# Placement of the FFN weight-word size reductions in the VectorE schedule of the attention loop

A Trainium2 kernel in raw Bass, reviewed for correctness before it was run.

## The reference

~~~python
import numpy as np
import jax
import jax.numpy as jnp
def _softmax(x, axis=-1):
    return jax.nn.softmax(x, axis=axis)
def _gelu(x):
    return jax.nn.gelu(x, approximate=True)
def _silu(x):
    return jax.nn.silu(x)
def _sigmoid(x):
    return jax.nn.sigmoid(x)
def _layernorm(x, axis=-1, eps=1e-05):
    m = jnp.mean(x, axis=axis, keepdims=True)
    v = jnp.var(x, axis=axis, keepdims=True)
    return (x - m) / jnp.sqrt(v + eps)
def _scatter_add(tgt, idx, src, axis=0):
    return tgt.at[idx].add(src)
def _segment_sum(src, seg, n):
    return jax.ops.segment_sum(src, seg, n)
kernel_name = 'mk_adaln_d1_jaxref_r2_f84720'
def setup_inputs(seed: int=0):
    np.random.seed(seed)
    _w = jnp.asarray
    def _L0_attn_setup():
        import jax, jax.numpy as jnp
        import numpy as np
        EPS_FEAT = 1.0 + 0.0001
        EPS_DEN = 1e-06
        def _linear_attention(x, W_qkv, b_qkv, W_out, b_out, num_heads=16):
            B, L, D = x.shape
            H = num_heads
            E = D // H
            qkv = x @ W_qkv + b_qkv
            q, k, v = jnp.split(qkv, 3, axis=-1)
            q = q.reshape(B, L, H, E)
            k = k.reshape(B, L, H, E)
            v = v.reshape(B, L, H, E)
            q = jax.nn.elu(q * E ** (-0.5)) + EPS_FEAT
            k = jax.nn.elu(k) + EPS_FEAT
            qL = jnp.moveaxis(q, 1, 0)
            kL = jnp.moveaxis(k, 1, 0)
            vL = jnp.moveaxis(v, 1, 0)
            kv0 = jnp.zeros((B, H, E, E), dtype=x.dtype)
            ks0 = jnp.zeros((B, H, E), dtype=x.dtype)
            def step(carry, qkv_t):
                kv_s, k_s = carry
                q_t, k_t, v_t = qkv_t
                kv_s = kv_s + jnp.einsum('bhe,bhf->bhef', k_t, v_t)
                k_s = k_s + k_t
                num = jnp.einsum('bhe,bhef->bhf', q_t, kv_s)
                den = jnp.einsum('bhe,bhe->bh', q_t, k_s)[..., None] + EPS_DEN
                return ((kv_s, k_s), num / den)
            _, out = jax.lax.scan(step, (kv0, ks0), (qL, kL, vL))
            out = jnp.moveaxis(out, 0, 1).reshape(B, L, D)
            return out @ W_out + b_out
        key = jax.random.key(seed)
        k1, k2, k3 = jax.random.split(key, 3)
        B, L, D = (4, 2048, 512)
        x = jax.random.normal(k1, (B, L, D), dtype=jnp.float32)
        W_qkv = jax.random.normal(k2, (D, 3 * D), dtype=jnp.float32) / np.sqrt(D)
        b_qkv = jnp.zeros((3 * D,), dtype=jnp.float32)
        W_out = jax.random.normal(k3, (D, D), dtype=jnp.float32) / np.sqrt(D)
        b_out = jnp.zeros((D,), dtype=jnp.float32)
        return {'x': x, 'W_qkv': W_qkv, 'b_qkv': b_qkv, 'W_out': W_out, 'b_out': b_out}
    _L0_attn_in = _L0_attn_setup()
    def _L0_ffn_setup():
        import jax, jax.numpy as jnp
        import numpy as np
        DIM = 512
        HIDDEN = 1536
        SCALE = 1.0 / 127.0
        def _dequant(w_int, dtype):
            return w_int.astype(dtype) * jnp.asarray(SCALE, dtype)
        key = jax.random.key(seed)
        k_x, k_g, k_u, k_d = jax.random.split(key, 4)
        x = jax.random.normal(k_x, (4, 1024, DIM), dtype=jnp.float32)
        w_gate = jax.random.randint(k_g, (HIDDEN, DIM), -127, 128, dtype=jnp.int32)
        w_up = jax.random.randint(k_u, (HIDDEN, DIM), -127, 128, dtype=jnp.int32)
        w_down = jax.random.randint(k_d, (DIM, HIDDEN), -127, 128, dtype=jnp.int32)
        return {'x': x, 'w_gate': w_gate, 'w_up': w_up, 'w_down': w_down}
    _L0_ffn_in = _L0_ffn_setup()
    _L0_c = _w((lambda *s: np.random.randn(*s).astype(np.float32) * 0.05)(1, 512))
    _L0_wmod = _w((lambda *s: np.random.randn(*s).astype(np.float32) * 0.05)(512, 6 * 512) * 512 ** (-0.5))
    _d = {'L0_attn_x': _L0_attn_in['x'], 'L0_attn_W_qkv': _L0_attn_in['W_qkv'], 'L0_attn_b_qkv': _L0_attn_in['b_qkv'], 'L0_attn_W_out': _L0_attn_in['W_out'], 'L0_attn_b_out': _L0_attn_in['b_out'], 'L0_ffn_w_gate': _L0_ffn_in['w_gate'], 'L0_ffn_w_up': _L0_ffn_in['w_up'], 'L0_ffn_w_down': _L0_ffn_in['w_down'], 'L0_c': _L0_c, 'L0_wmod': _L0_wmod}
    _x0 = _d['L0_attn_x']
    _d['L0_attn_x'] = jax.random.normal(jax.random.fold_in(jax.random.key(seed), 1), (1, 8192, 512), dtype=_x0.dtype)
    del _x0
    return _d
def reference(L0_attn_x, L0_attn_W_qkv, L0_attn_b_qkv, L0_attn_W_out, L0_attn_b_out, L0_ffn_w_gate, L0_ffn_w_up, L0_ffn_w_down, L0_c, L0_wmod):
    def _L0_attn_ref(x, W_qkv, b_qkv, W_out, b_out):
        import jax, jax.numpy as jnp
        import numpy as np
        EPS_FEAT = 1.0 + 0.0001
        EPS_DEN = 1e-06
        def _linear_attention(x, W_qkv, b_qkv, W_out, b_out, num_heads=16):
            B, L, D = x.shape
            H = num_heads
            E = D // H
            qkv = x @ W_qkv + b_qkv
            q, k, v = jnp.split(qkv, 3, axis=-1)
            q = q.reshape(B, L, H, E)
            k = k.reshape(B, L, H, E)
            v = v.reshape(B, L, H, E)
            q = jax.nn.elu(q * E ** (-0.5)) + EPS_FEAT
            k = jax.nn.elu(k) + EPS_FEAT
            qL = jnp.moveaxis(q, 1, 0)
            kL = jnp.moveaxis(k, 1, 0)
            vL = jnp.moveaxis(v, 1, 0)
            kv0 = jnp.zeros((B, H, E, E), dtype=x.dtype)
            ks0 = jnp.zeros((B, H, E), dtype=x.dtype)
            def step(carry, qkv_t):
                kv_s, k_s = carry
                q_t, k_t, v_t = qkv_t
                kv_s = kv_s + jnp.einsum('bhe,bhf->bhef', k_t, v_t)
                k_s = k_s + k_t
                num = jnp.einsum('bhe,bhef->bhf', q_t, kv_s)
                den = jnp.einsum('bhe,bhe->bh', q_t, k_s)[..., None] + EPS_DEN
                return ((kv_s, k_s), num / den)
            _, out = jax.lax.scan(step, (kv0, ks0), (qL, kL, vL))
            out = jnp.moveaxis(out, 0, 1).reshape(B, L, D)
            return out @ W_out + b_out
        return _linear_attention(x, W_qkv, b_qkv, W_out, b_out)
    def _L0_ffn_ref(x, w_gate, w_up, w_down):
        import jax, jax.numpy as jnp
        import numpy as np
        DIM = 512
        HIDDEN = 1536
        SCALE = 1.0 / 127.0
        def _dequant(w_int, dtype):
            return w_int.astype(dtype) * jnp.asarray(SCALE, dtype)
        wg = _dequant(w_gate, x.dtype)
        wu = _dequant(w_up, x.dtype)
        wd = _dequant(w_down, x.dtype)
        gate = jnp.einsum('bsd,hd->bsh', x, wg)
        up = jnp.einsum('bsd,hd->bsh', x, wu)
        h = jax.nn.silu(gate) * up
        return jnp.einsum('bsh,dh->bsd', h, wd)
    x = L0_attn_x
    mod = (_silu(L0_c) @ L0_wmod).reshape(L0_c.shape[0], 6, 1, -1)
    sa, ca, ga, sb, cb, gb = (mod[:, 0], mod[:, 1], mod[:, 2], mod[:, 3], mod[:, 4], mod[:, 5])
    ga = (2 * (ga >= 0) - 1) * jnp.maximum(jnp.abs(ga), 0.25)
    gb = (2 * (gb >= 0) - 1) * jnp.maximum(jnp.abs(gb), 0.25)
    h = _layernorm(x, axis=-1) * (1 + ca) + sa
    x = x + ga * _L0_attn_ref(h, L0_attn_W_qkv, L0_attn_b_qkv, L0_attn_W_out, L0_attn_b_out)
    h = _layernorm(x, axis=-1) * (1 + cb) + sb
    x = x + gb * _L0_ffn_ref(h, L0_ffn_w_gate, L0_ffn_w_up, L0_ffn_w_down)
    return x
_drawn_inputs = setup_inputs
def setup_inputs(seed=0):
    import zlib
    import numpy as np
    out = dict(_drawn_inputs(seed))
    spreads = {'L0_attn_b_qkv': (0.0, 0.1), 'L0_attn_b_out': (0.0, 0.1)}
    factors = {'L0_attn_W_qkv': 4.855}
    for name, (base, spread) in spreads.items():
        noise = np.random.default_rng([zlib.crc32(name.encode()), seed]).standard_normal(out[name].shape)
        drawn = base * np.exp(spread * noise) if base else spread * noise
        out[name] = jnp.asarray(drawn.astype(out[name].dtype))
    for name, factor in factors.items():
        out[name] = (out[name] * factor).astype(out[name].dtype)
    return out
~~~

## The kernel before

This version passed the check below.

Parts that the change does not touch are left out, as marked.

~~~python
from collections import namedtuple
from contextlib import ExitStack
import numpy as np
import concourse.bass as bass
from concourse import mybir
F32 = mybir.dt.float32
F32R = mybir.dt.float32r
I32 = mybir.dt.int32
ALU = mybir.AluOpType
ACT = mybir.ActivationFunctionType
AX = mybir.AxisListType
P = 128
L = 8192
D = 512
HID = 1536
E = 32
C = D // P
HB = HID // P
HPC = P // E
GT = 4
GN = GT * P
NG = L // GN
UNITS = 3 * C
FT = 2 * GT
FG = L // (FT * P)
EPS_LN = 1e-5
EPS_FEAT = 1e-4
EPS_DEN = 1e-6
Q_SCALE = float(E) ** -0.5
EXACT = 1024.0
SA, CA, SB, CB = range(4)
A11, A12, A22, A21, S2, S4, S1, S3 = range(8)
B11, B21, T1, T4, T2, B22, T3 = range(7)
SA_MOD, CA_MOD, GA_MOD, SB_MOD, CB_MOD, GB_MOD = range(6)
W_SCALE = float(np.float32(1.0 / 127.0))
Programs = namedtuple("Programs", "sync gpsimd scalar vector tensor")
Signals = namedtuple("Signals", "wide_ready wd_in xt_ps xf_ready a_ready y_gated y_ready y_out xr_ready state_ready op_ready pj_ready part_out b_ready sum_made b_high")
Shared = namedtuple("Shared", "xg xf h_hi h_lo ring b_hi b_lo full wd silu_sum saved gate h y x_res gb_row pairs sums dn")
Turned = namedtuple("Turned", "kt qt v r_den probs prod k_block k_sum a_hi a_lo")
Later = namedtuple("Later", "wd h_hi h_lo y_rows full")
MOVE = 16
# ... lines 42 to 52 left out
def build(nc, x, w_qkv, b_qkv, b_cols, w_out, b_out, c_vec, c_row, w_mod, w_mod_t, ffn_words, out):
    top = ExitStack()
    with top:
        def sem(name):
            return top.enter_context(nc.semaphore(name))
        def sbuf(stack, name, shape, dt=F32):
            return stack.enter_context(nc.sbuf_tensor(name, shape, dt))
        def psum(stack, name, shape):
            return stack.enter_context(nc.psum_tensor(name, shape, F32))
        x_mid = nc.dram_tensor("x_mid", (L, D), F32, kind="Internal").ap()
        k_dram = nc.dram_tensor("k_dram", (P, D), F32, kind="Internal").ap()
        gb_dram = nc.dram_tensor("gb_dram", (1, D), F32, kind="Internal").ap()
        downs = nc.dram_tensor("downs", (HB, P, D), F32, kind="Internal").ap()
        parts = nc.dram_tensor("parts", (HB, P, 8, 2, P), F32, kind="Internal").ap()
# ... lines 67 to 80 left out
        xt_hi, xt_lo = [None, None], [None, None]
        kt, qt, v, r_den = [None, None], [None, None], [None, None], [None, None]
        for i in range(2):
            xt_hi[i] = sbuf(top, f"xt_hi{i}", [P, C, GN], F32R)
            xt_lo[i] = sbuf(top, f"xt_lo{i}", [P, C, GN], F32R)
        for i in range(2):
            kt[i] = sbuf(top, f"kt{i}", [P, C, GN])
            qt[i] = sbuf(top, f"qt{i}", [P, C, GN])
            v[i] = sbuf(top, f"v{i}", [P, GT, D])
        r_den[1] = sbuf(top, "r_den1", [P, C, GN])
        probs = sbuf(top, "probs", [P, HPC, C * P])
        prod = sbuf(top, "prod", [P, 2, GN])
# ... lines 93 to 95 left out
        a_lo = sbuf(top, "a_lo", [P, D], F32R)
        r_den[0] = sbuf(top, "r_den0", [P, C, GN])
        turned = Turned(kt, qt, v, r_den, probs, prod, k_block, k_sum, a_hi, a_lo)
        later = Later(wd, h_hi, h_lo, y_rows, full)
        ga_row = sbuf(top, "ga_row", [P, D])
# ... lines 101 to 153 left out
def attention(nc, s, sem, sbuf, psum, ident, gb_dram, mod_col, half_neg, w_hi, w_lo, xt_hi, xt_lo, ga_row,
              gabo_row, bv_row, qk_bias, qk_neg, causal, den, den_eps, r_tok, c_col, norm, turned, later, wide, x, w_qkv, b_qkv,
              b_cols, w_out, b_out, c_vec, c_row, w_mod, w_mod_t, ffn_words, x_mid, k_dram, parts, downs):
    WQ, WK, WV, WO = 0, D, 2 * D, 3 * D
    xg, stats, mean_var, var_eps, rstd, x_in, ln_chain, var_ready, rstd_ready, xn_ready = norm
    z_exp = sbuf(s, "z_exp", [P, 2, GN])
    z_relu = sbuf(s, "z_relu", [P, 2, GN])
    kt, qt, v, r_den, probs, prod, k_block, k_sum, a_hi, a_lo = turned
    xf = sbuf(s, "xf", [P, 2, GN])
    k_past = sbuf(s, "k_past", [P, C])
    kv_diag = sbuf(s, "kv_diag", [P, C, P])
    k_tok = [sbuf(s, "k_tok", [P, D]), r_den[1][:, 0, :]]
    a_t = sbuf(s, "a_t", [P, D])
    x_res = sbuf(s, "x_res", [P, 2, D])
# ... lines 168 to 177 left out
    y_bank, turn_bank, x_bank = sc[:, 0, :], sc[:, 1, :], sc[:, 3, :]
    r_heads = r_den[0][:, 0, :]
    init_done, dve_passed = sem("init_done"), sem("dve_passed")
    xr_in, y_out = [sem(f"xr_in{i}") for i in range(2)], [sem(f"y_out{i}") for i in range(2)]
# ... lines 182 to 190 left out
    wd_in = [sem(f"wd_in{i}") for i in range(3)]
    unit_in, down_in, down_float, down_out = [sem(f"unit_in{i}") for i in range(2)], sem("down_in"), sem("down_float"), sem("down_out")
    unit_float, unit_made = [sem(f"unit_float{i}") for i in range(2)], sem("unit_made")
    part_out, made_out = [sem(f"part_out{i}") for i in range(2)], [sem(f"made_out{i}") for i in range(2)]
# ... lines 195 to 222 left out
    shared = Shared([xg[:, t, :] for t in range(GT)] + [z[:, i, :] for z in (z_exp, z_relu) for i in range(2)],
                    [xf[:, 0, :], xf[:, 1, :], r_den[0][:, 0, :], r_den[0][:, 1, :]],
                    [later.h_hi[:, j, :] for j in range(HB)], [later.h_lo[:, j, :] for j in range(HB)],
                    (blocks, filled), b_hi, b_lo, x_full, [later.wd[:, j, :] for j in range(HB)],
                    [r_den[0][:, 2, :], r_den[0][:, 3, :], bv_row[:, :]], [k_tok[0][:, :], flat_diag],
                    [k_sum[:, 1, :], gabo_row[:, :]], [later.y_rows[:, i, :] for i in range(2)], [a_t[:, :], y[:, :]],
                    [x_res[:, 0, :], x_res[:, 1, :], full[14], full[15]], ga_row,
                    [sc[:, 2, :], sc[:, 3, :]], [pj[:, 0, :], pj[:, 1, :]],
                    [num[:, :], sc[:, 0, :], sc[:, 1, :], state[:, :]])
    raw_qk = [buf[:, :, :].rearrange("p c n -> p (c n)").rearrange("p (k n) -> p k n", k=2) for buf in (kt[1], qt[1])]
    raw_v, raw_o = v[1], r_den[1]
    wt_sa, wt_ca, wt_sb, wt_cb = kt[0], qt[0], v[0], r_den[0]
    wm_late = (kt[1], qt[1])
    late_bank = tuple(sc[:, i, :] for i in range(2))
# ... lines 237 to 253 left out
    def sync(sp, first_loads):
# ... lines 255 to 279 left out
        def load_units(g, parity):
            wait(sp, a_ready, g * GT)
            for k in range(2):
                sp.dma_start(r_den[1 - parity][:, 2 + k, :].bitcast(I32), ffn_words[bass.ds(g * 2 + (k - 4), 1), :, :]
                             .rearrange("a p n -> (a p) n")).then_inc(unit_in[k], 16)
            sp.dma_start(r_den[1 - parity][:, 1, :].bitcast(I32), ffn_words[bass.ds(g + (2 * HB - 2), 1), :, :]
                         .rearrange("a p n -> (a p) n")).then_inc(down_in, 16)
        def store_parts(g, parity, k):
            wait(sp, unit_float[k], g - 1)
            sp.dma_start(parts[bass.ds(g + (-2), 1), :, 0:4, k, :].rearrange("a p o n -> (a p) o n"),
                         r_den[1 - parity][:, 2 + k, :].rearrange("p (o n) -> p o n", o=4)).then_inc(part_out[k], 16)
        def store_down(g, parity):
            wait(sp, down_float, g - 1)
            sp.dma_start(downs[bass.ds(g + (-2), 1), :, :].rearrange("a p n -> (a p) n"),
                         r_den[1 - parity][:, 1, :]).then_inc(down_out, 16)
        def store_made(g, parity, k):
            wait(sp, unit_made, g * 8 + (4 * k - 12))
            sp.dma_start(parts[bass.ds(g + (-2), 1), :, 4:8, k, :].rearrange("a p o n -> (a p) o n"),
                         r_den[1 - parity][:, 2 + k, :].rearrange("p (o n) -> p o n", o=4)).then_inc(made_out[k], 16)
        def load_turned(i, m, to):
            sp.dma_start(to[:, :, :], w_mod_t[m * D:(m + 1) * D, :].rearrange("(c p) k -> p c k", p=P)).then_inc(wt_in[i], 16)
# ... lines 301 to 365 left out
    def gpsimd(pool, low):
# ... lines 367 to 388 left out
        def make_parts(g, parity, k):
            wait(pool, part_out[k], g * 16 + (-16))
            made = g * 8 + (4 * k - 16)
            a11, a12, a22, a21 = (r_den[1 - parity][:, 2 + k, i * P:(i + 1) * P] for i in range(4))
            pool.tensor_tensor(out=a22, in0=a21, in1=a22, op=ALU.add).then_inc(unit_made, 1)
            pool.tensor_tensor(out=a21, in0=a11, in1=a21, op=ALU.subtract).then_inc(unit_made, 1)
# ... lines 395 to 444 left out
        def group(g, parity):
            ahead = not isinstance(g, int) or g + 1 < NG
            two_ahead = not isinstance(g, int) or g + 2 <= NG
            n = g + 1
            other = 1 - parity
            last = isinstance(g, int) and g == NG - 1
            last_bias(g, 0)
# ... lines 452 to 458 left out
            if ahead:
                q_times_sum(n, other, 0)
            last_bias(g, 1)
            if two_ahead or last:
                rstd_of(g + 2)
            if ahead:
                q_times_sum(n, other, 1)
            last_residual(g, 1)
            if not last:
# ... lines 468 to 471 left out
            if ahead:
                q_times_sum(n, other, 2)
            last_residual(g, 2)
            if not last:
                a_low(g * GT + 2)
            if ahead:
                q_times_sum(n, other, 3)
            last_bias(g, 3)
            if not isinstance(g, int):
# ... lines 481 to 490 left out
    def scalar(act, high):
# ... lines 492 to 529 left out
        def unit_to_float(g, parity, k):
            wait(act, most_ready, g * 3 + (2 * k - 4))
            buf = r_den[1 - parity][:, 2 + k, :]
            act.activation(buf, buf.bitcast(I32), ACT.Copy).then_inc(unit_float[k], 1)
        def down_to_float(g, parity):
            wait(act, most_ready, g * 3 + (-3))
            buf = r_den[1 - parity][:, 1, :]
            act.activation(buf, buf.bitcast(I32), ACT.Copy).then_inc(down_float, 1)
        def high_part(raw_w, i, at, hi_done, k):
# ... lines 539 to 576 left out
        def ahead_of_last(g, parity):
            n = g + 1
            other = 1 - parity
            looped = not isinstance(g, int)
            exp_relu(n, 0)
            exp_relu(n, 1)
# ... lines 583 to 588 left out
            a_high(g * GT + 1)
            if looped:
                unit_to_float(g, parity, 0)
                down_to_float(g, parity)
# ... lines 593 to 596 left out
            exp_relu(n, 7)
            if looped:
                act.wait_ge(down_out, g * 16 + (-16))
            xt_full(g + 2, 1, x_bank)
            xt_high(g + 2, parity, 1)
            state_out(g * GT + 2)
            a_high(g * GT + 2)
            if looped:
                unit_to_float(g, parity, 1)
            xt_full(g + 2, 2, x_bank)
            xt_high(g + 2, parity, 2)
            if looped:
                act.wait_ge(made_out[0], g * 16 + (-16))
            xt_full(g + 2, 3, x_bank)
            if looped:
                act.wait_ge(made_out[1], g * 16 + (-16))
            xt_high(g + 2, parity, 3)
# ... lines 614 to 630 left out
                high(0, op, 0)
            evacuate(NG + 1, 2, sc[:, 1, :])
            evacuate(NG + 1, 3, sc[:, 3, :])
            high(0, T1, 1)
            high(0, B22, 1)
            a_high(g * GT + 3)
        groups(act, 2, NG - 2, group)
    def vector(dve, sum_of, low):
        def norm_stats(g, tiles=range(GT)):
            wait(dve, x_in, 16 * (g + 1))
            for t in tiles:
                ins = dve.bn_stats(stats[:, t, :], xg[:, t, :])
            if tiles[-1] == GT - 1:
                ins.then_inc(ln_chain, 1)
        def norm_var(g):
            wait(dve, ln_chain, 2 * g + 1)
            wait(dve, xn_ready, g)
            if not isinstance(g, int):
                dve.sem_inc(dve_passed, 1)
            for t in range(GT):
                ins = dve.bn_aggr(mean_var[:, t, :], stats[:, t, :])
            ins.then_inc(ln_chain, 1)
            wait(dve, ln_chain, 2 * g + 2)
            dve.tensor_scalar(var_eps[:, 0:GT], mean_var[:, 0:GT, 1], EPS_LN, None, ALU.add).then_inc(var_ready, 1)
        def norm_x(g, tiles=range(GT)):
            wait(dve, rstd_ready, g + 1)
            for t in tiles:
                ins = dve.tensor_scalar(xg[:, t, :], xg[:, t, :], mean_var[:, t, 0:1], rstd[:, t:t + 1],
                                        ALU.subtract, ALU.mult)
            if tiles[-1] == GT - 1:
                ins.then_inc(xn_ready, 1)
        def a_low(tile):
            dve.wait_ge(a_hi_ready, tile + 1)
            dve.tensor_tensor(out=a_lo[:, :], in0=a_t[:, :], in1=a_hi[:, :].bitcast(F32),
                              op=ALU.subtract).then_inc(a_lo_ready, 1)
        def xt_low(g, parity, c):
            if isinstance(g, int) and g == NG:
                return
            wait(dve, xt_hi_done, g * C + c + 1)
            dve.tensor_tensor(out=xt_lo[parity][:, c, :], in0=xf[:, c % 2, :],
                              in1=xt_hi[parity][:, c, :].bitcast(F32), op=ALU.subtract).then_inc(xt_lo_done, 1)
        def feature(g, parity, n):
            kind, c = unit_of(n)
            to = (kt, qt)[kind][parity]
            wait(dve, exp_ready, g * 2 * C + n + 1)
            dve.scalar_tensor_tensor(to[:, c, :], z_relu[:, n % 2, :], EPS_FEAT, z_exp[:, n % 2, :],
                                     ALU.add, ALU.add).then_inc(phi_ready, 1)
            if kind == 0:
                wait(dve, phi_ready, g * 2 * C + n + 1)
                wait(dve, prod_ready, g * C + c - 1)
                first = isinstance(g, int) and g == 0
                wait(dve, past_ready, (g - 1) * C + c + 1)
                dve.tensor_tensor_scan(k_sum[:, c % 2, :], to[:, c, :], to[:, c, :],
                                       0.0 if first else k_past[:, c:c + 1],
                                       ALU.add, ALU.bypass).then_inc(ksum_ready, 1)
                wait(dve, ksum_ready, g * C + c + 1)
                dve.tensor_copy(k_past[:, c:c + 1], k_sum[:, c % 2, GN - 1:GN]).then_inc(past_ready, 1)
        def v_rows(g, parity, t):
            wait(dve, pj_ready, g * UNITS + 2 * C + t + 1)
            dve.tensor_tensor(out=v[parity][:, t, :], in0=pj[:, t % 2, :], in1=bv_row[:, :],
                              op=ALU.add).then_inc(v_ready, 1)
        def den_of(g, c):
            wait(dve, prod_ready, g * C + c + 1)
            dve.tensor_reduce(den[:, c, :], prod[:, c % 2, :].rearrange("p (b i) -> p b i", i=E), AX.X, ALU.add,
                              apply_transpose=True).then_inc(den_ready, 1)
        def recip(g, parity):
            wait(dve, den_ready, (g + 1) * C)
            even, odd = (slice(0, C, 2), slice(1, C, 2))
            low_half, high_half = slice(0, P // 2), slice(P // 2, P)
            dve.tensor_scalar(den_eps[:, even, :], den[:, even, :], EPS_DEN, None, ALU.add).then_inc(den_chain, 1)
            for to, of in ((low_half, high_half), (high_half, low_half)):
                dve.tensor_scalar(den_eps[to, odd, :], den[of, odd, :], EPS_DEN, None, ALU.add).then_inc(den_chain, 1)
            wait(dve, den_chain, g * 3 + 3)
            dve.reciprocal(r_tok[:, parity, :, :], den_eps[:, :, :]).then_inc(rden_ready, 1)
        def spread(tile, g, parity, t):
            wait(dve, rden_ready, g + 1)
            wait(dve, a_ready, tile)
            blocks_of_t = r_tok[:, parity, :, t * (P // E):(t + 1) * (P // E)].rearrange("p c (b a) -> p c b a", a=1)
            dve.transpose(r_heads.rearrange("p (c b i) -> p c b i", c=C, i=E),
                          blocks_of_t.broadcast_to([P, C, P // E, E])).then_inc(r_spread, 1)
        def k_blocks(g, parity, t):
            tile = g * GT + t
            wait(dve, phi_ready, g * 2 * C + 2 * C - 1)
            wait(dve, state_ready, tile - 1)
            wait(dve, k_moved[(t + 1) % 2], MOVE * (g * 2 + (t + 1) // 2))
            dve.transpose(k_block[:, :].rearrange("p (b c e) -> p c b e", b=P // E, c=C),
                          kt[parity][:, :, t * P:(t + 1) * P].rearrange("p c (b i) -> p c b i", i=E)).then_inc(kblock_ready, 1)
        def mask(tile):
            wait(dve, sc_ready, tile + 1)
            for h in range(HPC):
                dve.tensor_tensor(out=probs[:, h, :].rearrange("p (c i) -> p c i", c=C),
                                  in0=sc[:, h, :].rearrange("p (c i) -> p c i", c=C),
                                  in1=causal[:, :].rearrange("p (a i) -> p a i", a=1).broadcast_to([P, C, P]),
                                  op=ALU.mult).then_inc(probs_ready, 1)
        def divide(tile, g, parity, t):
            wait(dve, num_ready, tile + 1)
            wait(dve, r_spread, tile + 1)
            wait(dve, a_lo_ready, tile)
            for odd, bank in enumerate((num, odd_bank(tile, t))):
                ins = dve.tensor_tensor(out=a_t[:, :].rearrange("p (k e i) -> p e k i", e=2, k=2)[:, odd, :, :],
                                        in0=bank[:, :].rearrange("p (k e i) -> p e k i", e=2, k=2)[:, odd, :, :],
                                        in1=r_heads.rearrange("p (k e i) -> p e k i", e=2, k=2)[:, odd, :, :],
                                        op=ALU.mult)
            ins.then_inc(a_ready, 1)
        def gate_y(tile):
            wait(dve, op_ready, tile + 1)
            if isinstance(tile, int) and tile == 0:
                dve.wait_ge(ga_ready, 2)
            wait(dve, y_ready, tile)
            dve.tensor_tensor(out=y[:, :], in0=y_bank_of(tile), in1=ga_row[:, :],
                              op=ALU.mult).then_inc(y_gated, 1)
        def gate_last(g, t):
            tile = g * GT + t - 1
            if not isinstance(tile, int) or tile >= 0:
                gate_y(tile)
        def word_size(slot, words, landed):
            wait(dve, *landed)
            dve.tensor_reduce(most[:, slot:slot + 1], words.bitcast(I32), AX.X, ALU.max,
                              apply_absolute_value=True).then_inc(most_ready, 1)
        def merge_sizes(g):
            wait(dve, most_ready, g * 3 + (-2))
            wait(dve, most_merged, g + (-1))
            dve.tensor_tensor(out=most_of_all[:, :], in0=most_of_all[:, :], in1=most[:, :],
                              op=ALU.max).then_inc(most_merged, 1)
        chain = [0]
        def link(ins):
            chain[0] += 1
            ins.then_inc(late_chain, 1)
            dve.wait_ge(late_chain, chain[0])
        def modulation_column(i, wt, row):
            dve.wait_ge(wt_in[i], 16)
            for c in range(C):
                ins = dve.tensor_tensor_reduce(junk[:, :], wt[:, c, :], silu_row[:, :], 1.0, 0.0, ALU.mult, ALU.add,
                                               mod_col[:, row, c:c + 1])
                link(ins)
        dve.memset(half_neg[:, :], -0.5)
        dve.memset(ones[:, :], 1.0)
        dve.memset(most[:, :], 0.0).then_inc(most_ready, 1)
        dve.memset(most_of_all[:, :], 0.0).then_inc(most_merged, 1)
        dve.memset(kv_diag[:, :, :], 0.0).then_inc(init_done, 1)
        norm_stats(0)
        norm_var(0)
        dve.wait_ge(c_ready, 1)
        modulation_column(0, wt_sa, SA)
        norm_x(0)
        modulation_column(1, wt_ca, CA)
        dve.tensor_scalar(mod_col[:, CA, :], mod_col[:, CA, :], 1.0, None, ALU.add).then_inc(mod_ready, 1)
        for k in range(C):
            dve.wait_ge(qk_hi, k + 1)
            dve.tensor_tensor(out=w_lo[:, k, 0:2 * D], in0=raw_qk[k // 2][:, k % 2, :],
                              in1=w_hi[:, k, 0:2 * D].bitcast(F32), op=ALU.subtract).then_inc(qk_lo, 1)
            xt_low(0, 0, k)
        dve.wait_ge(qkb_in, 16)
        link(dve.tensor_scalar(qk_bias[:, 0, :], qk_bias[:, 0, :], Q_SCALE, None, ALU.mult))
        dve.tensor_scalar(qk_neg[:, :, :], qk_bias[:, :, :], -1.0, None, ALU.mult).then_inc(bias_ready, 1)
        dve.wait_ge(const_done, 2)
        dve.wait_ge(c_ready, 2)
        for k in range(C):
            ins = dve.tensor_scalar(c_bc[:, k, :], causal[:, :], 0.0, c_col[:, k:k + 1], ALU.mult, ALU.add)
        ins.then_inc(c_bc_ready, 1)
        feature(0, 0, 0)
        feature(0, 0, 1)
        modulation_column(2, wt_sb, SB)
        dve.sem_inc(col_ready, 1)
        feature(0, 0, 2)
        modulation_column(3, wt_cb, CB)
        dve.tensor_scalar(mod_col[:, CB, :], mod_col[:, CB, :], 1.0, None, ALU.add).then_inc(col_ready, 1)
        feature(0, 0, 3)
        norm_stats(1)
        norm_var(1)
        den_of(0, 0)
        feature(0, 0, 4)
        feature(0, 0, 5)
        den_of(0, 1)
        norm_x(1)
        feature(0, 0, 6)
        k_blocks(0, 0, 0)
        dve.wait_ge(bv_in, 16)
        v_rows(0, 0, 0)
        den_of(0, 2)
        feature(0, 0, 7)
        v_rows(0, 0, 1)
        xt_low(1, 1, 0)
        xt_low(1, 1, 1)
        v_rows(0, 0, 2)
        den_of(0, 3)
        xt_low(1, 1, 2)
        xt_low(1, 1, 3)
        v_rows(0, 0, 3)
        recip(0, 0)
        dve.wait_ge(gb_saved, 16)
        def ahead_of_last(g, parity):
            n = g + 1
            other = 1 - parity
            looped = not isinstance(g, int)
            near_last = isinstance(g, int) and g == NG - 2
            first = isinstance(g, int) and g == 0
            mask(g * GT)
            if not first:
                v_rows(g, parity, 3)
            feature(n, other, 0)
            spread(g * GT, g, parity, 0)
            feature(n, other, 1)
            k_blocks(g, parity, 1)
            gate_last(g, 0)
            if not first:
                norm_stats(g + 2, range(3))
            divide(g * GT, g, parity, 0)
            if near_last:
                dve.wait_ge(beyond_ps, 1)
                dve.tensor_scalar(wide[:, :], x_bank[0:1, 0:1], 0.5, None, ALU.is_gt).then_inc(wide_ready, 1)
            mask(g * GT + 1)
            norm_stats(g + 2, range(0 if first else 3, GT))
            norm_var(g + 2)
            feature(n, other, 2)
            spread(g * GT + 1, g, parity, 1)
            k_blocks(g, parity, 2)
            den_of(n, 0)
            feature(n, other, 3)
            if looped:
                word_size(0, r_den[other][:, 2, :], (unit_in[0], g * 16 + (-16)))
            gate_last(g, 1)
            if looped:
                word_size(1, r_den[other][:, 1, :], (down_in, g * 16 + (-16)))
            feature(n, other, 4)
            norm_x(g + 2)
            divide(g * GT + 1, g, parity, 1)
            mask(g * GT + 2)
            spread(g * GT + 2, g, parity, 2)
            k_blocks(g, parity, 3)
            feature(n, other, 5)
            den_of(n, 1)
            feature(n, other, 6)
            xt_low(g + 2, parity, 0)
            feature(n, other, 7)
            gate_last(g, 2)
            divide(g * GT + 2, g, parity, 2)
            den_of(n, 2)
            xt_low(g + 2, parity, 1)
            if looped:
                word_size(2, r_den[other][:, 3, :], (unit_in[1], g * 16 + (-16)))
            mask(g * GT + 3)
            v_rows(n, other, 0)
            spread(g * GT + 3, g, parity, 3)
            k_blocks(n, other, 0)
            den_of(n, 3)
            v_rows(n, other, 1)
            xt_low(g + 2, parity, 2)
            v_rows(n, other, 2)
            recip(n, other)
            gate_last(g, 3)
            xt_low(g + 2, parity, 3)
            divide(g * GT + 3, g, parity, 3)
            if looped:
                merge_sizes(g)
        def group(g, parity):
            last = isinstance(g, int) and g == NG - 1
            checked = isinstance(g, int) and g == NG - 2
            if checked:
                dve.wait_ge(most_merged, HB + 1)
                dve.tensor_reduce(most_word[:, :], most_of_all[:, :], AX.X, ALU.max).then_inc(most_merged, 1)
                dve.wait_ge(most_merged, HB + 2)
                dve.tensor_scalar(beyond[:, :], most_word[:, :], EXACT, None, ALU.is_gt).then_inc(beyond_ready, 1)
            if not last:
                return ahead_of_last(g, parity)
            mask(g * GT)
            v_rows(g, parity, 3)
            spread(g * GT, g, parity, 0)
            k_blocks(g, parity, 1)
            norm_stats(NG + 1, range(2))
            gate_last(g, 0)
            divide(g * GT, g, parity, 0)
            norm_stats(NG + 1, range(2, 3))
            a_low(g * GT)
            norm_stats(NG + 1, range(3, GT))
            norm_var(NG + 1)
            mask(g * GT + 1)
            spread(g * GT + 1, g, parity, 1)
            k_blocks(g, parity, 2)
            gate_last(g, 1)
            divide(g * GT + 1, g, parity, 1)
            norm_x(NG + 1, range(1))
            a_low(g * GT + 1)
            norm_x(NG + 1, range(1, GT))
            mask(g * GT + 2)
            spread(g * GT + 2, g, parity, 2)
            gate_last(g, 2)
            sum_of(0, T1, 0)
            divide(g * GT + 2, g, parity, 2)
            sum_of(0, T2, 0)
            a_low(g * GT + 2)
            mask(g * GT + 3)
            spread(g * GT + 3, g, parity, 3)
            gate_last(g, 3)
            low(0, T1, 0)
            sum_of(0, T1, 1)
            sum_of(0, T3, 0)
            divide(g * GT + 3, g, parity, 3)
            sum_of(0, T2, 1)
            a_low(g * GT + 3)
        groups(dve, 2, NG - 2, group)
        def last_tile():
            gate_y(NG * GT - 1)
        return last_tile
    def tensor(pe):
        def x_turn(g, c, bank):
            wait(pe, xn_ready, g + 1)
            wait(pe, xf_ready, g * C + c - (C if isinstance(g, int) and g < 2 else 0))
            for t in range(GT):
                mm = pe.transpose(bank[:, t * P:(t + 1) * P], xg[:, t, c * P:(c + 1) * P], ident[:, :])
            mm.then_inc(xt_ps, 1)
        def turn_second(i, bank):
            pe.wait_ge(xn_ready, NG + 2)
            c = (0, 2, 1, 3)[i]
            for t in range(GT):
                mm = pe.transpose(bank[:, t * P:(t + 1) * P], xg[:, t, c * P:(c + 1) * P], ident[:, :])
            mm.then_inc(xt_ps, 1)
        def project(g, parity, u):
            kind, c = unit_of(u)
            first = isinstance(g, int) and g == 0 and u == 0
            if u == 0 and not first:
                wait(pe, xt_lo_done, (g + 1) * C)
            if u < 2:
                wait(pe, v_ready, (g - 1) * C + 3 + u)
            elif u < 2 * C + 2:
                wait(pe, relu_ready, g * 2 * C + u - 1)
            else:
                wait(pe, v_ready, g * C + u - 2 * C - 1)
            to = pj[:, u % 2, :]
            passes = [(hi_w, hi_x, k) for hi_w, hi_x in ((1, 1), (1, 0), (0, 1)) for k in range(C)]
            for i, (hi_w, hi_x, k) in enumerate(passes):
                w = w_hi if hi_w else w_lo
                xt = (xt_hi if hi_x else xt_lo)[parity]
                if first and hi_w and hi_x:
                    pe.wait_ge(qk_hi, k + 1)
                    pe.wait_ge(xt_hi_done, k + 1)
                elif first and hi_w:
                    pe.wait_ge(xt_lo_done, k + 1)
                elif first:
                    pe.wait_ge(qk_lo, k + 1)
                if kind == 2:
                    mm = pe.matmul(to, xt[:, k, c * P:(c + 1) * P], w[:, k, WV:WV + D],
                                   start=(i == 0), stop=(i == len(passes) - 1))
                else:
                    at = (WK, WQ)[kind] + c * P
                    mm = pe.matmul(to, w[:, k, at:at + P], xt[:, k, :],
                                   start=(i == 0), stop=(i == len(passes) - 1))
            mm.then_inc(pj_ready, 1)
        def scores(tile, g, parity, t):
            if t == 0:
                wait(pe, phi_ready, (g + 1) * 2 * C)
            wait(pe, y_gated, min(tile - 1, (NG - 1) * GT - 1) if isinstance(tile, int) else tile - 1)
            if isinstance(tile, int) and tile == (NG - 2) * GT + 1:
                pe.wait_ge(wide_ready, 1)
            if not isinstance(g, int) or g + 2 <= NG:
                wait(pe, xf_ready, (g + 2) * C + (0, 0, 0, 2)[t])
            else:
                wait(pe, xf_ready, (NG + 1) * C + (0, 0, 0, 2)[t])
            cols = slice(t * P, (t + 1) * P)
            for c in range(C):
                for h in range(HPC):
                    rows = slice(h * E, (h + 1) * E)
                    mm = pe.matmul(sc[:, h, c * P:(c + 1) * P], kt[parity][rows, c, cols], qt[parity][rows, c, cols],
                                   start=True, stop=True)
            mm.then_inc(sc_ready, 1)
        def numerators(tile, g, parity, t):
            wait(pe, kv_ready, tile)
            wait(pe, a_ready, tile)
            if g < NG - 1 and t < 3:
                pe.wait_ge(relu_ready, (g + 1) * 2 * C + 3 * t + 2)
            elif g < NG - 1:
                pe.wait_ge(v_ready, (g + 1) * C + 3)
            elif t < 3:
                pe.wait_ge(v_ready, NG * C - 1)
            else:
                pe.wait_ge(probs_ready, tile * HPC + 1)
            for c in range(C):
                for h in range(HPC):
                    rows = slice(h * E, (h + 1) * E)
                    pe.matmul(num_part(tile, t, c, h), kv_diag[rows, c, rows], qt[parity][rows, c, t * P:(t + 1) * P],
                              start=(c < 2), stop=False, skip_group_check=True)
            wait(pe, v_ready, g * C + t + 1)
            wait(pe, probs_ready, (tile + 1) * HPC)
            for c in range(C):
                for h in range(HPC):
                    f = c * P + h * E
                    mm = pe.matmul(num_part(tile, t, c, h), v[parity][:, t, f:f + E],
                                   probs[:, h, c * P:(c + 1) * P], start=False, stop=(c >= 2),
                                   skip_group_check=True)
            mm.then_inc(num_ready, 1)
        def add_state(g, parity, t):
            wait(pe, k_moved[t % 2], MOVE * (g * 2 + t // 2 + 1))
            for c in range(C):
                for h in range(HPC):
                    f = slice(c * P + h * E, c * P + (h + 1) * E)
                    kf = slice(h * P + c * E, h * P + (c + 1) * E)
                    mm = pe.matmul(state[h * E:(h + 1) * E, f], k_tok[t % 2][:, kf], v[parity][:, t, f],
                                   start=False, stop=False, skip_group_check=True)
            mm.then_inc(state_ready, 1)
        def out_project(tile):
            wait(pe, a_lo_ready, tile + 1)
            if tile == (NG - 1) * GT - 1:
                pe.wait_ge(v_ready, NG * C)
            if not isinstance(tile, int) or tile + 1 < (NG - 1) * GT:
                wait(pe, probs_ready, (tile + 1) * HPC + 1)
            elif tile + 1 < NG * GT:
                pe.wait_ge(y_gated, tile)
            passes = [(a, w, c) for a, w in ((a_hi, w_hi), (a_hi, w_lo), (a_lo, w_hi)) for c in range(C)]
            for i, (a, w, c) in enumerate(passes):
                mm = pe.matmul(y_bank_of(tile), a[:, c * P:(c + 1) * P], w[:, c, WO:WO + D],
                               start=(i == 0), stop=(i == len(passes) - 1))
            mm.then_inc(op_ready, 1)
        def gate_products(i):
            pe.wait_ge(wm_late_in[i], 16)
            pe.wait_ge(xf_ready, C)
            pe.wait_ge(c_bc_ready, 1)
            for k in range(C):
                mm = pe.matmul(late_bank[i], c_bc[:, k, :], wm_late[i][:, k, :],
                               start=(k == 0), stop=(k == C - 1))
            mm.then_inc(late_mm, 1)
        def clear_state():
            pe.matmul(state[:, :], kv_diag[:, 0, :], kv_diag[:, :, :].rearrange("p c f -> p (c f)"),
                      start=True, stop=False, skip_group_check=True)
        pe.wait_ge(const_done, 1)
# ... lines 1055 to 1746 left out
_INS = ["L0_attn_x", "L0_attn_W_qkv", "L0_attn_b_qkv", "L0_attn_W_out", "L0_attn_b_out",
        "L0_c", "L0_wmod"]
_TURNED = ("L0_c",)
# ... lines 1750 to 1754 left out
def kernel(**inputs):
# ... lines 1756 to 1759 left out
    for name in _INS:
# ... lines 1761 to 1773 left out
        for label, a in layouts:
            arrays[label] = np.ascontiguousarray(a)
            args.append(nc.dram_tensor(label, a.shape, mybir.dt.from_np(a.dtype), kind="ExternalInput").ap())
    a = np.ascontiguousarray(word_blocks(inputs["L0_ffn_w_gate"], inputs["L0_ffn_w_up"], inputs["L0_ffn_w_down"]))
    arrays["in_ffn_words"] = a
    args.append(nc.dram_tensor("in_ffn_words", a.shape, mybir.dt.from_np(a.dtype), kind="ExternalInput").ap())
    out = nc.dram_tensor("out", (1, L, D), F32, kind="ExternalOutput").ap()
# ... lines 1781 to 1784 left out
~~~

## The change

In the looped groups, VectorE takes the largest absolute value of the three FFN weight blocks that each group stages in the idle `r_den` buffer. The change issues the first two reductions near the start of the group, right after the first causal mask and the last `v_rows`. VectorE would otherwise wait there for the next group's first projection. The third reduction, the merge and all semaphore targets stay as they were.

~~~diff
--- before.py
+++ after.py
@@ -827,8 +827,11 @@
             first = isinstance(g, int) and g == 0
             mask(g * GT)
             if not first:
                 v_rows(g, parity, 3)
+            if looped:
+                word_size(0, r_den[other][:, 2, :], (unit_in[0], g * 16 + (-16)))
+                word_size(1, r_den[other][:, 1, :], (down_in, g * 16 + (-16)))
             feature(n, other, 0)
             spread(g * GT, g, parity, 0)
             feature(n, other, 1)
             k_blocks(g, parity, 1)
@@ -846,13 +849,9 @@
             spread(g * GT + 1, g, parity, 1)
             k_blocks(g, parity, 2)
             den_of(n, 0)
             feature(n, other, 3)
-            if looped:
-                word_size(0, r_den[other][:, 2, :], (unit_in[0], g * 16 + (-16)))
             gate_last(g, 1)
-            if looped:
-                word_size(1, r_den[other][:, 1, :], (down_in, g * 16 + (-16)))
             feature(n, other, 4)
             norm_x(g + 2)
             divide(g * GT + 1, g, parity, 1)
             mask(g * GT + 2)
~~~

## The check

The check is the build for the chip, then a run in the instruction-level simulator with its race detector on. The run must end, and the outputs must be finite and agree with the reference within bounds. The ways it can end:

A. it passes
B. a data race: two accesses to the same memory (SBUF, PSUM or DRAM) that nothing orders, a PSUM bank conflict among them
C. a semaphore race: a wait that different increments can meet, or an increment or clear that is not ordered with a wait and can change what the wait sees
D. deadlock or hang: instructions wait on each other for ever, whether the build finds the cycle, the simulator stops, or the run times out
E. NaN or inf turns up in an output or on the way
F. wrong values: finite, but they differ from the reference by more than the check allows
G. a read of memory that was never written or still holds another tile's data, or an access out of bounds
H. the build refuses the kernel: no space, an operand or instruction that the hardware rules do not allow, or a check of the builder such as low-precision accumulation
I. the chip stops the program with an error

## The review, before the run

**Counts.** Loop trips are g = 2..13, which is 12 = HB trips.
- `unit_in[0]` and `down_in` gain 16 per trip, and the waits ask for `g * 16 + (-16)`. That is 16 at g = 2 and 192 at g = 13, so they match.
- The order on `most_ready` is still slot 0, 1, 2 after the initial memset increment. At g = 2, ScalarE waits for 2 (`unit_to_float` k=0), 3 (`down_to_float`) and 4 (k=1), and `merge_sizes` waits for 4. All still name the right reduction.
- `most_merged` still ends at HB + 1 for the `checked` group.

**Staged data.** Sync writes `r_den[1 - parity][:, 1..3, :]` and VectorE reads it after the full DMA increment. ScalarE converts in place only after `most_ready`. `r_heads` and `k_tok[1]` use slice 0, so they do not overlap. Safe.

**Next load against this wait.** `load_units(g+1)` waits for `a_ready` at `(g+1)*GT`. That count comes from the last divide of group g, which follows all three reductions. No increment for the next trip can overtake a wait of this one.

**Earlier `most_ready`.** Another engine might have relied on this signal to prove that VectorE had reached feature 3 or `gate_last(g, 1)`. Integer groups run the same schedule with none of these signals, so the attention dataflow must already be ordered without them. Safe.

**The `most` tile.** `merge_sizes(g-1)` reads all of `most`, and the next `word_size(0)` writes column 0.
- Before, a self-wait on `phi_ready` inside `feature` lay between them. Now only `mask` and `v_rows` do. The `unit_in` wait reaches back only to the last divide, which precedes the merge.
- What remains is a write after a read on one in-order engine. The passing kernel already has that without a wait: in `make_parts`, `out=a22, in0=a21` is followed directly by `out=a21`.
- The write-after-write on `most` is closed by the merge's `most_ready` wait. `most_of_all` is closed by its `most_merged` wait.

**Deadlock, the least trusted place.** VectorE now blocks on two DMAs before `feature(n, other, 0)`, `k_blocks(g, parity, 1)` and `gate_last(g, 0)`. Sync is in order too, and its group body is not shown.
- If sync puts `load_units(g)` behind the store of tile g*GT-1, it needs `gate_last(g, 0)`. If it puts it behind a move of k block 1, it needs `k_blocks(g, parity, 1)`. Both now come after the wait, and either would close a cycle at g = 2.
- The old placement tolerated both orders.
- Evidence against: the load's own condition, `wait(sp, a_ready, g * GT)`, is met by the last divide of group g-1. It would be redundant behind either of those two operations, so it points to a load issued at the top of the group. This is an inference, because the author also writes some redundant waits.
- If the load is at the top, its DMAs need nothing from the rest of VectorE's group g. The previous trip's stores are finished too, since ScalarE waits for `made_out[1]` before `xt_high(g + 2, parity, 3)`. VectorE then only stalls for the transfer.

**Other points.** Shapes, dtypes and the int32 views are unchanged. No PSUM operand moves. VectorE runs the same reductions on the same data, so the numerics are unchanged. No allocation is added and no unwritten memory is read.

The chances below rest mainly on sync's unseen order.

A 0.62, B 0.08, C 0.02, D 0.25, E 0.005, F 0.01, G 0.005, H 0.005, I 0.005

Forecast: A

## The result

The version failed with a data race.

~~~text
RaceCondition: Single-core race (core 0)
WRITE(most) without proper synchronization with prior op READ(most) which is DVE instruction #357, but this WRITE is only synchronized with DVE instructions through #356.
Prior Instruction I-4610 : DVE TensorTensor wait:S[most_merged]>=R[DVE_tmp_4607] out=[dt.float32@most_of_all_set:[[3, 128], [1, 3]]] in=[dt.float32@most_of_all_set:[[3, 128], [1, 3]], dt.float32@most_set:[[3, 128], [1, 3]]] op=AluOpType.max  update:S[most_merged]++1
Current Instruction I-4625 : DVE TensorReduce wait:S[unit_in0]>=R[DVE_tmp_4622] out=[dt.float32@most_set:[[3, 128], [1, 1]]] in=[dt.int32@r_den0_set+1024:[[2048, 128], [1, 512]]] op=AluOpType.max axis=AxisListType.X apply_absolute_value=True  update:S[most_ready]++1
~~~

## The repair

A later version passed the same check. Against the failing version:

~~~diff
--- before.py
+++ after.py
@@ -737,19 +737,21 @@
             if isinstance(tile, int) and tile == 0:
                 dve.wait_ge(ga_ready, 2)
             wait(dve, y_ready, tile)
             dve.tensor_tensor(out=y[:, :], in0=y_bank_of(tile), in1=ga_row[:, :],
                               op=ALU.mult).then_inc(y_gated, 1)
         def gate_last(g, t):
             tile = g * GT + t - 1
             if not isinstance(tile, int) or tile >= 0:
                 gate_y(tile)
-        def word_size(slot, words, landed):
+        def word_size(g, slot, words, landed):
+            if slot == 0:
+                wait(dve, most_merged, g + (-1))
             wait(dve, *landed)
             dve.tensor_reduce(most[:, slot:slot + 1], words.bitcast(I32), AX.X, ALU.max,
                               apply_absolute_value=True).then_inc(most_ready, 1)
         def merge_sizes(g):
             wait(dve, most_ready, g * 3 + (-2))
             wait(dve, most_merged, g + (-1))
             dve.tensor_tensor(out=most_of_all[:, :], in0=most_of_all[:, :], in1=most[:, :],
                               op=ALU.max).then_inc(most_merged, 1)
         chain = [0]
@@ -823,20 +825,20 @@
             n = g + 1
             other = 1 - parity
             looped = not isinstance(g, int)
             near_last = isinstance(g, int) and g == NG - 2
             first = isinstance(g, int) and g == 0
             mask(g * GT)
             if not first:
                 v_rows(g, parity, 3)
             if looped:
-                word_size(0, r_den[other][:, 2, :], (unit_in[0], g * 16 + (-16)))
-                word_size(1, r_den[other][:, 1, :], (down_in, g * 16 + (-16)))
+                word_size(g, 0, r_den[other][:, 2, :], (unit_in[0], g * 16 + (-16)))
+                word_size(g, 1, r_den[other][:, 1, :], (down_in, g * 16 + (-16)))
             feature(n, other, 0)
             spread(g * GT, g, parity, 0)
             feature(n, other, 1)
             k_blocks(g, parity, 1)
             gate_last(g, 0)
             if not first:
                 norm_stats(g + 2, range(3))
             divide(g * GT, g, parity, 0)
             if near_last:
@@ -861,19 +863,19 @@
             den_of(n, 1)
             feature(n, other, 6)
             xt_low(g + 2, parity, 0)
             feature(n, other, 7)
             gate_last(g, 2)
             divide(g * GT + 2, g, parity, 2)
             den_of(n, 2)
             xt_low(g + 2, parity, 1)
             if looped:
-                word_size(2, r_den[other][:, 3, :], (unit_in[1], g * 16 + (-16)))
+                word_size(g, 2, r_den[other][:, 3, :], (unit_in[1], g * 16 + (-16)))
             mask(g * GT + 3)
             v_rows(n, other, 0)
             spread(g * GT + 3, g, parity, 3)
             k_blocks(n, other, 0)
             den_of(n, 3)
             v_rows(n, other, 1)
             xt_low(g + 2, parity, 2)
             v_rows(n, other, 2)
             recip(n, other)
~~~

## Why

**The two accesses.** `merge_sizes(g)` is the last VectorE work of a looped group. It reads all three columns through `in1=most[:, :]`. The next group's `word_size(0, ...)` writes column 0 through `most[:, slot:slot + 1]`. The message names this pair: a TensorTensor that reads `most_set` with pattern `[3, 128], [1, 3]`, then a TensorReduce that writes `[3, 128], [1, 1]`. The reduce reads `r_den0_set+1024`, which is `r_den[0][:, 2, :]`, so `other` is 0 and the reduce belongs to a parity-1 group.

**What ordered them before.** In the old placement, `spread(g * GT, ...)` and `divide(g * GT, ...)` of the same group ran between the merge and the reduce. `divide` has `wait(dve, r_spread, tile + 1)`. VectorE's own spread, issued after the merge, makes that increment. Passing the wait therefore proved that VectorE had completed work beyond the merge. That wait names `r_spread`, not `most`; it protected `most` as a side effect. The self-waits on `phi_ready` in `feature` and on `ln_chain` in `norm_var`, which also stood before the old reduce, gave the same proof.

**What orders them after the change.** Only `mask(g * GT)` and `v_rows(g, parity, 3)` stand between. They wait for `sc_ready` and `pj_ready`, which TensorE increments. Then comes the wait on `unit_in[0]`.
- The DMA behind `unit_in[0]` was issued after `wait(sp, a_ready, g * GT)`.
- For g = 3 that is 12, made by the divide of tile 11, the last of group 2.
- That divide stands directly before `merge_sizes(2)` in code order.
- So the proof stops just short of the merge. This fits "only synchronized with DVE instructions through #356" with the merge as #357.

Nothing that the reduce has waited for shows that the merge has finished reading.

**The repair.** These lines remove the fault:

`if slot == 0:`
`wait(dve, most_merged, g + (-1))`

The memset brings `most_merged` to 1, and each merge adds 1.
- At g = 2 the wait asks for 1, which the memset gives.
- At g = 3 it asks for 2, which the merge of group 2 gives.
- At g = 13 it asks for 12, which the merge of group 12 gives.

The producer always stands earlier in the same VectorE stream, so the wait cannot deadlock. The merge increments on completion, when its read is over. This is a real ordering edge between reader and writer, so it cures the hazard as the checker defines it. The early placement is kept.

Slots 1 and 2 need no wait of their own, because they follow slot 0 on the same engine and the merge is already complete. The edits at the call sites only pass `g`. For slots 1 and 2 that argument changes nothing.

**Not settled.** How the tool numbers VectorE instructions is not shown, so matching #356 to the last divide is an inference from code order. Nor is it shown why the Pool pair in `make_parts` draws no objection in the passing kernel.

## On a chip

Probably only the checker objects: the merge reads three elements per partition, and four `mask` instructions and one `v_rows` instruction follow it on VectorE before the reduce, which must take in 512 elements before it writes. The Trainium skill's page "VectorE: DVE Perf Modes" measures stale data on one engine for a read after a write, and reports that one intervening DVE op removes it. It has no measurement of a write after a read between two instructions, and the kernel was not run on a chip.

## The review in hindsight

The review found the exact pair and the exact reach: "The `unit_in` wait reaches back only to the last divide, which precedes the merge." That agrees with the tool's message. The step that went wrong is the next one: "What remains is a write after a read on one in-order engine. The passing kernel already has that without a wait: in `make_parts`".

It assumed that a Pool pair whose second instruction reads and rewrites the same view speaks for VectorE, where a reduce overwrites one column of a tile that another instruction read.

VectorE's own code pointed the other way. `spread` has `wait(dve, a_ready, tile)` before it overwrites `r_heads`, which the previous `divide` read. `norm_var` has `wait(dve, xn_ready, g)` before it overwrites `mean_var`, which the previous `norm_x` read. Both are VectorE waiting for its own earlier reader, so in-order issue was not being relied on there.

The deadlock given 0.25 did not occur: the repaired version keeps both DMA waits in the same early place and passed. The counts for `unit_in`, `most_ready` and `most_merged` were right.

## What to carry to other kernels

When an instruction moves earlier on its engine, list the waits it jumps over, including an engine's waits on its own semaphores. Any of them may have been the only proof that an earlier reader of the destination had finished, even if it was written for another buffer. For a small tile reused every trip, look at the last reader of one trip and the first writer of the next, and check that a wait on the reader's completion stands between them. In-order issue on one engine did not satisfy the race detector here for a write after a read.
